# A change to a kernel

A Trainium2 kernel in raw Bass. Each change is traced through the code before it is run; then its result is given, and at the end why.

## The inputs

The reference program's inputs, by name, type and shape:

~~~text
x: float32 [16, 56, 256]
ctx_1024: float32 [16, 1500, 128]
mask_BxS2_bf1: bool [16, 1500]
L0_xattn_Wq: float32 [256, 2048]
L0_xattn_Wk: float32 [128, 1024]
L0_xattn_Wv: float32 [128, 1024]
L0_xattn_Wo: float32 [2048, 256]
L0_ffn_factors: float32 [8, 256, 256]
L0_ffn_bias: float32 [256]
L1_xattn_Wq: float32 [256, 2048]
L1_xattn_Wk: float32 [128, 2048]
L1_xattn_Wv: float32 [128, 2048]
L1_xattn_Wo: float32 [2048, 256]
L1_xattn_gq: float32 [128]
L1_xattn_gk: float32 [128]
L1_ffn_w_router: float32 [256, 16]
L1_ffn_we1: float32 [16, 256, 128]
L1_ffn_we3: float32 [16, 256, 128]
L1_ffn_we2: float32 [16, 128, 256]
L1_ffn_ws1: float32 [256, 512]
L1_ffn_ws3: float32 [256, 512]
L1_ffn_ws2: float32 [512, 256]
~~~

## The kernel

This version passes the check below. Parts that the changes do not touch are left out, as marked.

~~~python
from collections import namedtuple
from contextlib import ExitStack
import concourse.bass as bass
# ... lines 4 to 9 stand in the diff
AX = mybir.AxisListType
B, QS, D = 16, 56, 256
S, C = 1500, 128
H, HD, G0 = 16, 128, 8
KT, NT = 125, 12
QW, HALF = H * QS, H * QS // 2
TT, NTT = 112, 8
KC = D // 128
RANK, E, HS = 8, 16, 512
NEXP = E + HS // 128
# ... lines 20 to 26 stand in the diff
NG = 4
DVE_G = 3
STEPS = ["MMMMMA"] * 3 + ["MMMNNA"] * 3 + ["NNNNNA"] * 2 + ["TNNNNNA"] + ["NNNNNA"] * 3
SIDE = "".join(STEPS)
NSIDE = len(SIDE)
STEP_AT = [sum(len(x) for x in STEPS[:t]) for t in range(NT + 1)]
SIDE_V = sum(x != "A" for x in SIDE)
SIDE_A = SIDE.count("A")
assert (SIDE.count("M"), SIDE.count("N"), SIDE_A) == (QBLK * NMC, NT * DVE_G, NT) and NSIDE % 2 == 1
def need(eng, sem, value):
    if isinstance(value, int) and value <= 0:
        return
    eng.wait_ge(sem, value)
def side_number(k):
    return SIDE[:k].count(SIDE[k])
def side_done(s, batch, k):
    if SIDE[k] == "A":
        return s.side_act, SIDE_A * batch + SIDE[:k + 1].count("A")
    return s.side_dve, SIDE_V * batch + sum(x != "A" for x in SIDE[:k + 1])
def layer_norm_vector(dve, m, s):
# ... lines 47 to 52 left out
    dve.tensor_scalar(m.vareps[:, :], m.meanvar[:, :, 1], LN_EPS, None, ALU.add).then_inc(s.ln_var, 1)
    dve.wait_ge(s.ln_std, 1)
    dve.reciprocal(m.rstd[:, :], m.std[:, :]).then_inc(s.ln_rstd, 1)
    dve.wait_ge(s.ln_rstd, 1)
    for j in range(NTT):
        dve.tensor_scalar(m.xn[:, j, :], m.x[:, j, :], m.meanvar[:, j, 0:1], m.rstd[:, j:j + 1],
                          ALU.subtract, ALU.mult).then_inc(s.xn, 1)
# ... lines 60 to 63 left out
def semaphores(sem, tag, names):
    return namedtuple("Semaphores", names)(*[sem(f"{tag}_{n}") for n in names])
class Buffers:
    pass
class Banks:
    def __init__(self, jobs, sems, count=8):
        self.jobs, self.sems, self.count = jobs, sems, count
    def number(self, n):
        return sum(j[0] == self.jobs[n][0] for j in self.jobs[:n + 1])
    def wait_free(self, pe, n):
        if n >= self.count:
            pe.wait_ge(self.sems[self.jobs[n - self.count][0]], self.number(n - self.count))
def before_attention(nc, m, a, tag, sem):
    s = semaphores(sem, tag, LN_SEMAPHORES + ["ld_x", "ld_mask", "ld_const", "ld_w0", "ld_w1", "const", "ready", "on_act", "on_dve", "xnT",
                 "fold", "w_hi", "g_hi", "mcount"])
    jobs = [("act", "fold", i) for i in range(8)]
# ... lines 80 to 84 left out
    with ExitStack() as ctx:
        sb = lambda n, sh, dt: ctx.enter_context(nc.sbuf_tensor(f"{tag}_{n}", sh, dt))
# ... lines 87 to 97 left out
        def _(sp):
            sp.dma_start(wqT[:, :, :], a.wqT0).then_inc(s.ld_w0, 16)
            sp.dma_start(wkT0[:, :, :], a.wkT0).then_inc(s.ld_w0, 16)
            sp.dma_start(m.x[:, :, :], a.x).then_inc(s.ld_x, 16)
            sp.dma_start(wkT1[:, :, :], a.wkT1).then_inc(s.ld_w1, 16)
            sp.dma_start(wk1[:, :], a.wk1).then_inc(s.ld_w1, 16)
# ... lines 104 to 109 stand in the diff
            act.wait_ge(s.ld_w1, 32)
            act.activation(m.norm_hi[:, DVE_G * 512:], wk1[:, :], ACT.Copy).then_inc(s.w_hi, 1)
            for n, (who, kind, i) in enumerate(jobs):
                bank = bk[n % 8]
                if kind == "fold":
                    act.wait_ge(s.ready, n + 1)
                    act.activation(fold[:, 2 * i:2 * i + 2, :, :], bank[:, :], ACT.Copy, scale=SCALE).then_inc(s.on_act, 1)
                elif kind == "gram":
                    act.wait_ge(s.ready, n + 1)
                    act.activation(m.norm_hi[:, 512 * i:512 * i + 512], bank[:, :], ACT.Copy).then_inc(s.g_hi, 1)
                elif kind == "turn":
                    act.wait_ge(s.ready, n + 1)
                    act.activation(m.xnT[:, i // 2, HALF * (i % 2):HALF * (i % 2) + HALF], bank[:, 0:HALF],
                                   ACT.Copy).then_inc(s.on_act, 1)
                elif who == "act":
                    act.wait_ge(s.ready, n + 1)
                    h, half = i // 2, i % 2
                    act.activation(m.qs[:, 8 * half:8 * half + 8, h, :],
                                   bank[:, 0:HALF].rearrange("p (b q) -> p b q", q=QS), ACT.Copy).then_inc(s.on_act, 1)
        @block.vector
        def _(dve):
            dve.memset(m.ones[:, :], 1.0).then_inc(s.const, 1)
            dve.memset(m.ones8[:, :].bitcast(F32), 1.0).then_inc(s.const, 1)
            dve.memset(m.eps[:, :], RMS_EPS).then_inc(s.const, 1)
            dve.wait_ge(s.ld_x, 16)
            layer_norm_vector(dve, m, s)
            dve.wait_ge(s.ld_mask, 16)
            dve.tensor_scalar(m.mask_bias[:, :, :], masku[:, :, :], MASKED, -MASKED, ALU.mult, ALU.add).then_inc(s.const, 1)
            dve.tensor_copy(maskf[:, :, :], masku[:, :, :]).then_inc(s.mcount, 1)
            dve.wait_ge(s.mcount, 1)
            dve.tensor_reduce(msum[:, :], maskf[:, :, :], AX.X, ALU.add).then_inc(s.mcount, 1)
# ... lines 141 to 143 left out
            for n, (who, kind, i) in enumerate(jobs):
# ... lines 145 to 148 left out
                if kind == "gram":
                    dve.wait_ge(s.g_hi, i + 1)
                    cols = slice(512 * i, 512 * i + 512)
                    dve.tensor_tensor(m.norm_lo[:, cols], bank[:, :], m.norm_hi[:, cols].bitcast(F32),
                                      ALU.subtract).then_inc(s.on_dve, 1)
                elif kind == "valid":
                    dve.tensor_scalar(m.valid[:, :], bank[:, 0:B], 1.0, None, ALU.min).then_inc(s.on_dve, 1)
                else:
                    h, half = i // 2, i % 2
                    dve.tensor_copy(m.qs[:, 8 * half:8 * half + 8, h, :],
                                    bank[:, 0:HALF].rearrange("p (b q) -> p b q", q=QS)).then_inc(s.on_dve, 1)
        @block.tensor
        def _(pe):
            for n, (who, kind, i) in enumerate(jobs):
# ... lines 163 to 176 left out
                        last = pe.matmul(bank[:, 128 * c:128 * c + 128], wkT1[:, h, :], wkT1[:, h, :],
                                         start=True, stop=True)
                elif kind == "valid":
                    pe.wait_ge(s.mcount, 2)
                    pe.wait_ge(s.const, 1)
# ... lines 182 to 188 stand in the diff
                        last = pe.transpose(bank[:, TT * c:TT * c + TT], m.xn[:, j, 128 * (i // 2):128 * (i // 2) + 128],
                                            m.ident[0:TT, 0:TT])
                else:
                    if i == 0:
                        pe.wait_ge(s.on_act, 12)
                    h, half = i // 2, i % 2
                    for kc in range(KC):
                        last = pe.matmul(bank[:, 0:HALF], fold[:, h, kc, :], m.xnT[:, kc, HALF * half:HALF * half + HALF],
# ... lines 197 to 225 stand in the diff
            msq = sb("msq", [KT, NT, 12], F32)
            msqa = sb("msqa", [KT, NT, 4], F32)
# ... lines 228 to 238 stand in the diff
            with eng.Fori(1, B // 2 - 1) as i:
                body(2 * i, 0, True, True)
# ... lines 241 to 256 stand in the diff
            def body(b, par, nxt, nxt2):
                if nxt:
                    load_nat(b + 1, 1 - par)
                if nxt2:
                    load_land(b + 2)
                    if first:
# ... lines 263 to 272 left out
        def _(act):
            def high_parts(b, par):
                act.wait_ge(s.ld_land, 16 * (b + 1))
                need(act, s.scores, NT * (b - 1))
                act.activation(chi[par][:, :], land[:, :], ACT.Copy).then_inc(s.ctx_hi, 1)
# ... lines 278 to 286 stand in the diff
                if t == 0:
                    need(act, s.rk_pre, 2 * b)
                bank = side[(k + par) % 2]
                for c in range(4):
                    sq = bank[0:KT, 128 * c:128 * c + 128]
                    last = act.activation(sq, sq, ACT.Square, accum_out=msqa[:, t, c:c + 1])
                last.then_inc(s.side_act, 1)
            def exp(b, par, t):
                if first:
                    act.wait_ge(s.scores, NT * b + t + 1)
                    src = slots[0:KT, slot_of(par, t), :, 0:HALF]
# ... lines 298 to 311 stand in the diff
                if first:
                    act.activation(dst, psO[:, :, 0:HALF], ACT.Copy, scale=m.valid[:, bass.ds(b, 1)]).then_inc(s.o_raw, 1)
                else:
# ... lines 315 to 353 stand in the diff
                    q, v = side_done(s, b - 1, SIDE.rindex("M"))
# ... lines 355 to 377 stand in the diff
                mask_row(1)
            batches(pool, body)
        @block.vector
        def _(dve):
            def max_chunk(b, par, k):
                i = side_number(k)
                j, c = i // NMC, i % NMC
                dve.wait_ge(s.side_pe, NSIDE * b + k + 1)
                if i == 0:
                    dve.wait_ge(s.mask_row, b + 1)
                    need(dve, s.negmax, b)
                bank = side[(k + par) % 2][0:TT, 0:MC]
                dve.sem_inc(s.dve_passed, 1)
                dve.tensor_tensor_reduce(bank, bank, mrow[:, MC * c:MC * c + MC], 1.0, -3.0e38, ALU.add, ALU.max,
                                         mx[:, j, c:c + 1]).then_inc(s.side_dve, 1)
                if i == QBLK * NMC - 1:
                    q, v = side_done(s, b, k)
                    dve.wait_ge(q, v)
                    dve.tensor_reduce(negmax[:, :], mx[:, :, :], AX.X, ALU.max, negate=True).then_inc(s.negmax, 1)
            def spread_shift(b, par, k):
                dve.wait_ge(s.side_pe, NSIDE * b + k + 1)
                need(dve, s.scores, NT * (b - 1))
                src = side[(k + par) % 2][0:QBLK, 0:TT].unsqueeze(1).to_broadcast([QBLK, QBLK, TT])
                dve.tensor_tensor(shift[par][:, :].rearrange("p (j c) -> p j c", c=TT), src,
                                  m.diag[:, :].rearrange("p (j c) -> p j c", c=TT), ALU.mult).then_inc(s.side_dve, 1)
            def norms(b, par, k):
# ... lines 404 to 412 stand in the diff
                dve.wait_ge(s.side_pe, NSIDE * b + k + 1)
# ... lines 414 to 420 stand in the diff
                {"M": max_chunk, "N": norms, "T": spread_shift}[SIDE[k]](b, par, k)
            def norms_out(b):
                dve.wait_ge(s.side_dve, SIDE_V * (b + 1))
                dve.wait_ge(s.side_act, SIDE_A * (b + 1))
                dst = m.rk[:, bass.ds(b, 1), :, :].rearrange("p o t h -> p (o t) h")
                dve.tensor_scalar(dst[:, :, 0:12], msq[:, :, :], 1.0 / HD, RMS_EPS, ALU.mult, ALU.add).then_inc(s.rk_pre, 1)
                dve.tensor_scalar(dst[:, :, 12:16], msqa[:, :, :], 1.0 / HD, RMS_EPS, ALU.mult, ALU.add).then_inc(s.rk_pre, 1)
            def scale_scores(b, par, t):
                dve.wait_ge(s.scores, NT * b + t + 1)
                need(dve, s.probs, NT * b + t - 1)
                src = slots[0:KT, slot_of(par, t), :, 0:HALF].rearrange("p a (h q) -> p a h q", q=QS)
# ... lines 432 to 509 stand in the diff
                if k == 0:
                    pe.wait_ge(s.ctx_hi, b + 1)
                    pe.wait_ge(s.q_hi, b + 1)
                if k >= 2:
                    pe.wait_ge(*side_done(s, b, k - 2))
                elif not (isinstance(b, int) and b == 0):
                    pe.wait_ge(*side_done(s, b - 1, k - 2 + NSIDE))
                if kind == "M":
                    j, c = i // NMC, i % NMC
                    last = pe.matmul(bank[0:TT, 0:MC], qhi[par][:, TT * j:TT * j + TT], chi[par][:, MC * c:MC * c + MC],
                                     start=True, stop=True)
                elif kind == "T":
                    pe.wait_ge(s.negmax, b + 1)
                    last = pe.transpose(bank[0:QBLK, 0:TT], negmax[:, :], m.ident[0:TT, 0:TT])
                else:
                    t, g = (i // DVE_G, i % DVE_G) if kind == "N" else (i, DVE_G)
                    keys, cols = slice(KT * t, KT * t + KT), slice(512 * g, 512 * g + 512)
                    if kind == "A":
                        if t == 0:
                            pe.wait_ge(s.ctx_lo, b + 1)
                        pe.matmul(bank[0:KT, :], clo[par][:, keys], m.norm_hi[:, cols], start=True, stop=False)
                    pe.matmul(bank[0:KT, :], chi[par][:, keys], m.norm_lo[:, cols], start=kind == "N", stop=False)
# ... lines 532 to 558 stand in the diff
    jobs += [("dve", "out", i) for i in range(4)]
    jobs += [("act", "turn", i) for i in range(4)]
    jobs += [("dve", "ffn", j) for j in range(NTT)]
    jobs += [("act", "turn2", i) for i in range(4)]
    banks = Banks(jobs, {"act": s.on_act, "dve": s.on_dve})
    with ExitStack() as ctx:
        sb = lambda n, sh, dt: ctx.enter_context(nc.sbuf_tensor(f"{tag}_{n}", sh, dt))
# ... lines 566 to 570 left out
        fac = sb("fac", [128, KC, RANK, D], F32)
# ... lines 572 to 577 left out
        sq = [sb(f"sq{i}", [HD, HALF], F32) for i in range(2)]
        std = [sb(f"std{i}", [HD, HALF], F32) for i in range(2)]
        qn = [sb(f"qn{i}", [HD, HALF], F32) for i in range(2)]
        block = ctx.enter_context(nc.Block())
        NQ = 2 * H
        first_q = len(jobs)
# ... lines 584 to 589 stand in the diff
            sp.dma_start(wq[:, :, :], a.wq1).then_inc(s.ld_wq, 16)
            sp.dma_start(wkT[:, :, :], a.wkT1).then_inc(s.ld_wk, 16)
            sp.dma_start(gains[:, :], a.gains).then_inc(s.ld_g, 16)
        @block.scalar
        def _(act):
            for n, (who, kind, i) in enumerate(jobs):
# ... lines 596 to 603 left out
                act.wait_ge(s.ready, n + 1)
                if kind == "vo":
                    act.activation(vo[:, 2 * i:2 * i + 2, :], bank[:, :], ACT.Copy).then_inc(s.on_act, 1)
                elif kind == "outT":
                    act.activation(yT[:, i // 2, HALF * (i % 2):HALF * (i % 2) + HALF], bank[:, 0:HALF],
                                   ACT.Copy).then_inc(s.on_act, 1)
                else:
                    act.activation(m.xnT[:, i // 2, HALF * (i % 2):HALF * (i % 2) + HALF], bank[:, 0:HALF],
                                   ACT.Copy).then_inc(s.on_act, 1)
            for n in range(NQ + 3):
                if n < NQ:
                    act.wait_ge(s.q, n + 1)
                    need(act, s.ms, n - 1)
                    act.activation(sq[n % 2][:, :], bk[n % 4][:, 0:HALF], ACT.Square).then_inc(s.sq, 1)
                if 1 <= n <= NQ:
                    act.wait_ge(s.ms, n)
                    need(act, s.rinv, n - 2)
                    act.activation(std[(n - 1) % 2][:, :], bk[4 + (n - 1) % 2][:, 0:HALF], ACT.Sqrt, bias=m.eps[:, 0:1],
                                   scale=1.0 / HD).then_inc(s.std, 1)
                if n >= 3:
                    k = n - 3
                    act.wait_ge(s.qf, k + 1)
                    act.activation(m.qs[:, 8 * (k % 2):8 * (k % 2) + 8, k // 2, :],
# ... lines 627 to 632 stand in the diff
            dve.tensor_scalar(gain[:, :], gains[:, 0:1], gains[:, 1:2], SCALE, ALU.mult, ALU.mult).then_inc(s.gain, 1)
            for n, (who, kind, i) in enumerate(jobs):
                bank = bk[n % 8]
                if kind == "turn" and i == 0:
                    dve.wait_ge(s.on_dve, 4)
                    layer_norm_vector(dve, m, s1)
                    dve.wait_ge(s.ld_bias, 16)
                    dve.wait_ge(s1.xn, NTT)
                    dve.tensor_tensor(m.x[:, :, :], m.x[:, :, :], bias[:, :].unsqueeze(1).to_broadcast([TT, NTT, D]),
                                      ALU.add).then_inc(s.bias, 1)
                    dve.wait_ge(s.rk_std, 1)
                    dve.reciprocal(m.rk[:, :, :, :], m.rk[:, :, :, :]).then_inc(s.rk_inv, 1)
                if kind == "turn2" and i == 0:
                    dve.wait_ge(s.on_dve, 4 + NTT)
# ... lines 647 to 649 left out
                dve.wait_ge(s.ready, n + 1)
                if kind == "out":
                    dve.tensor_tensor(m.x[:, 2 * i:2 * i + 2, :], bank[0:TT, :].rearrange("p (j d) -> p j d", d=D),
                                      m.x[:, 2 * i:2 * i + 2, :], ALU.add).then_inc(s.on_dve, 1)
                else:
                    if i == 0:
                        dve.wait_ge(s.bias, 1)
                    dve.scalar_tensor_tensor(m.x[:, i, :], bank[0:TT, 0:D], float(RANK) ** -0.5, m.x[:, i, :],
                                             ALU.mult, ALU.add).then_inc(s.on_dve, 1)
            dve.wait_ge(s.gain, 1)
            for n in range(NQ):
                dve.wait_ge(s.std, n + 1)
                need(dve, s.qf, n - 1)
                dve.reciprocal(qn[n % 2][:, :], std[n % 2][:, :]).then_inc(s.rinv, 1)
# ... lines 664 to 725 left out
def after_attention(nc, m, a, out, tag, sem):
    s = semaphores(sem, tag, LN_SEMAPHORES + ["ld_wv", "ld_wo", "ld_r", "ready", "on_act", "on_dve", "logit", "exp", "rt", "cw", "st",
                 "ld_e0", "ld_e1", "h1", "h3", "silu", "hid", "y", "add", "cwe", "st_out"])
    jobs = [("act", "vo", i) for i in range(8)]
# ... lines 730 to 734 left out
    with ExitStack() as ctx:
        sb = lambda n, sh, dt: ctx.enter_context(nc.sbuf_tensor(f"{tag}_{n}", sh, dt))
# ... lines 737 to 864 left out
        def _(pe):
            for n, (who, kind, i) in enumerate(jobs):
# ... lines 867 to 900 left out
                last.then_inc(s.ready, 1)
            pe.wait_ge(s.logit, 2)
            def body(e, par):
# ... lines 904 to 916 left out
                for j in range(NTT):
# ... lines 918 to 920 left out
                    last = pe.matmul(bk[4 + j // 2][0:TT, D * (j % 2):D * (j % 2) + D], hid[par][:, TT * j:TT * j + TT],
                                     w[:, 512:512 + D], start=True, stop=True)
                    if j % 2 == 1:
                        last.then_inc(s.y, 1)
            experts(pe, body)
def build(nc, a, out):
    with ExitStack() as ctx:
# ... lines 928 to 954 stand in the diff
def kernel(**inputs):
    import numpy as np
    import concourse.bacc as bacc
    from concourse import mybir as _mybir
    from concourse.bass_utils import run_bass_kernel_spmd as run
# ... lines 960 to 969 left out
    arrays = {
        "x": c(i["x"].reshape(8, 112, 256).transpose(1, 0, 2)),
        "ctxT": c(ctx.transpose(2, 0, 1)),
        "ctxN": c(ctx.reshape(16, 12, 125, 128).transpose(0, 2, 1, 3)),
        "mask": c(mask),
# ... lines 975 to 980 stand in the diff
        "factors": c(i["L0_ffn_factors"].reshape(8, 2, 128, 256).transpose(2, 1, 0, 3)),
        "bias": i["L0_ffn_bias"].reshape(1, 256),
        "wq1": chunks(i["L1_xattn_Wq"]), "wkT1": heads(i["L1_xattn_Wk"], 16), "wvT1": heads(i["L1_xattn_Wv"], 16),
        "wk1": c(i["L1_xattn_Wk"][:, 1536:]),
# ... lines 985 to 997 left out
~~~

## The check

Each version is built for the chip and then run in the instruction-level simulator with its race detector on. The run must end, and the outputs must be finite and agree with the reference within bounds. A version can fail by a data race, a semaphore race, a deadlock, NaN or inf, wrong values, a read of memory that it has not written, or a refusal by the build. The simulator fills memory that was never written with NaN and refuses most reads of bytes that still belong to an earlier tile.

## Change 1, to the kernel above

~~~diff
--- before.py
+++ after.py
@@ -4,6 +4,7 @@
 from concourse import mybir
 F32 = mybir.dt.float32
 F32R = mybir.dt.float32r
+BF16 = mybir.dt.bfloat16
 U8 = mybir.dt.uint8
 ALU = mybir.AluOpType
 ACT = mybir.ActivationFunctionType
@@ -20,7 +21,7 @@
 TOPK = 4
 LN_EPS = 1e-5
 RMS_EPS = 1e-5
-MASKED = 30000.0
+MASKED = 32768.0
 SCALE = float(HD) ** -0.5
 MC, NMC = 500, 3
 QBLK = 8
@@ -104,6 +105,8 @@
             sp.dma_start(masku[:, :, :], a.mask_cols).then_inc(s.ld_mask, 16)
             sp.dma_start(m.ident[:, :], a.ident).then_inc(s.ld_const, 16)
             sp.dma_start(m.diag[:, :], a.diag).then_inc(s.ld_const, 16)
+            sp.dma_start(m.row_of[:, :, :], a.row_of).then_inc(s.ld_const, 16)
+            sp.dma_start(m.pick[:, :, :], a.pick).then_inc(s.ld_const, 16)
         @block.scalar
         def _(act):
             layer_norm_scalar(act, m, s)
@@ -182,7 +185,7 @@
                     last = pe.matmul(bank[:, 0:B], m.ones[0:KT, :], msum[:, :], start=True, stop=True)
                 elif kind == "turn":
                     if i == 0:
-                        pe.wait_ge(s.ld_const, 32)
+                        pe.wait_ge(s.ld_const, 64)
                         pe.wait_ge(s.xn, NTT)
                     for c in range(4):
                         j = 4 * (i % 2) + c
@@ -197,29 +200,33 @@
                                          start=kc == 0, stop=kc == KC - 1)
                 last.then_inc(s.ready, 1)
 def attention(nc, m, a, tag, sem, first):
-    names = ["ld_land", "ld_nat0", "ld_nat1", "ld_mask", "ctx_hi", "ctx_lo", "q_hi", "q_lo", "nat_hi", "xq", "mask_row",
-             "scores", "scaled", "probs", "pv", "acc", "den", "inv", "o_raw", "o_done", "side_pe", "side_dve",
-             "side_act", "negmax", "shift", "rk_pre", "dve_passed", "pool_passed"]
-    s = semaphores(sem, tag, names)
-    ld_nat = [s.ld_nat0, s.ld_nat1]
+    s = semaphores(sem, tag, [
+        "ld_land", "ld_nat", "ld_mask", "ctx_hi", "ctx_lo", "q_hi", "q_lo", "nat_hi", "nat_lo", "xq", "mask_row",
+        "scores", "scaled", "probs", "p_hi", "p_lo0", "p_lo1", "pv", "acc", "den", "inv", "spread", "o_raw", "o_done",
+        "side_pe", "side_dve", "side_act", "negmax", "rk_pre", "dve_passed", "pool_passed"])
     consumed = s.probs if first else s.scaled
+    LAG = 1 if first else 2
+    NP = 2 if first else 3
+    POOL_LO = NT // 2 if first else 0
     with ExitStack() as ctx:
         sb = lambda n, sh, dt: ctx.enter_context(nc.sbuf_tensor(f"{tag}_{n}", sh, dt))
         psum = lambda n, sh: ctx.enter_context(nc.psum_tensor(f"{tag}_{n}", sh, F32))
         land = sb("land", [C, S], F32)
         chi = [sb(f"chi{i}", [C, S], F32R) for i in range(2)]
         clo = [sb(f"clo{i}", [C, S], F32R) for i in range(2)]
-        nat = [sb(f"nat{i}", [KT, NT, C], F32) for i in range(2)]
+        nat = sb("nat", [KT, NT, C], F32)
+        nhi = [sb(f"nhi{i}", [KT, NT, C], F32R) for i in range(2)]
+        nlo = [sb(f"nlo{i}", [KT, NT, C], F32R) for i in range(2)]
         qhi = [sb(f"qhi{i}", [C, QW], F32R) for i in range(2)]
         qlo = [sb(f"qlo{i}", [C, QW], F32R) for i in range(2)]
-        P = [sb(f"probs{i}", [KT, QW], F32) for i in range(3)]
-        acc = [sb(f"acc{i}", [KT, QW], F32) for i in range(2)]
-        inv = sb("inv", [128, QW], F32)
+        P = [sb(f"probs{i}", [KT, QW], F32) for i in range(NP)]
+        phi = [sb(f"phi{i}", [KT, QW], F32R) for i in range(NP)]
+        plo = [sb(f"plo{i}", [KT, QW], F32R) for i in range(NP)]
+        acc = sb("acc", [KT, QW], F32)
+        inv = sb("inv", [QBLK, TT], F32)
         if first:
-            nathi = sb("nathi", [KT, NT, C], F32R)
-            xq = sb("xq", [KT, NT, C], F32)
             masku = sb("masku", [TT, S], U8)
-            mrow = sb("mrow", [TT, S], F32)
+            mrow = sb("mrow", [TT, S], BF16)
             mx = sb("mx", [TT, QBLK, NMC], F32)
             negmax = sb("negmax", [TT, QBLK], F32)
             shift = [sb(f"shift{i}", [QBLK, QW], F32R) for i in range(2)]
@@ -228,11 +235,19 @@
             side = [psum(f"side{i}", [128, 512]) for i in range(2)]
         else:
             scaled = [sb(f"scaled{i}", [KT, QW], F32) for i in range(2)]
+            norm_banks = psum("norm", [128, 2, 512])
         slots = psum("slots", [128, 2, 2, 512])
         psO = psum("psO", [128, 2, 512])
         block = ctx.enter_context(nc.Block())
         def slot_of(par, t):
-            return par if t == 0 else (par + 1 + t) % 2
+            return (par, 1 - par)[t] if first and t < 2 else (par + 1 + t) % 2 if first else t % 2
+        def norm_slot(par):
+            return slots[:, par, :, :] if first else norm_banks[:, :, :]
+        def low_done(eng, b, t):
+            if POOL_LO:
+                eng.wait_ge((s.p_lo0, s.p_lo1)[t % 2], POOL_LO * b + t // 2 + 1)
+            else:
+                eng.wait_ge(s.p_lo1, NT * b + t + 1)
         def batches(eng, body):
             body(0, 0, True, True)
             body(1, 1, True, True)
@@ -241,16 +256,20 @@
                 body(2 * i + 1, 1, True, True)
             body(B - 2, 0, True, False)
             body(B - 1, 1, False, False)
+        def ahead(b, par, t, nxt):
+            if t + LAG < NT:
+                return [(b, par, t + LAG)]
+            return [(b + 1, 1 - par, t + LAG - NT)] if nxt else []
         @block.sync
         def _(sp):
             def load_land(b):
                 need(sp, s.ctx_lo, b)
                 sp.dma_start(land[:, :], a.ctxT[:, bass.ds(b, 1), :]).then_inc(s.ld_land, 16)
             def load_nat(b, par):
-                need(sp, s.pv, NT * (b - 1))
+                need(sp, s.nat_lo, b)
                 if first:
-                    need(sp, s.xq, b - 1)
-                sp.dma_start(nat[par][:, :, :], a.ctxN[bass.ds(b, 1), :, :, :]).then_inc(ld_nat[par], 16)
+                    need(sp, s.side_dve, SIDE_V * b)
+                sp.dma_start(nat[:, :, :], a.ctxN[bass.ds(b, 1), :, :, :]).then_inc(s.ld_nat, 16)
             def load_mask(b):
                 need(sp, s.mask_row, b)
                 sp.dma_start(masku[:, :], a.mask[bass.ds(b, 1), :].to_broadcast([TT, S])).then_inc(s.ld_mask, 16)
@@ -278,9 +297,9 @@
                 act.activation(qhi[par][:, :], m.qs[:, bass.ds(b, 1), :, :].rearrange("p o h q -> p (o h q)"),
                                ACT.Copy).then_inc(s.q_hi, 1)
             def nat_high(b, par):
-                act.wait_ge(ld_nat[par], 16 * (b // 2 + 1))
-                need(act, s.xq, b)
-                act.activation(nathi[:, :, :], nat[par][:, :, :], ACT.Copy).then_inc(s.nat_hi, 1)
+                act.wait_ge(s.ld_nat, 16 * (b + 1))
+                need(act, s.pv, NT * (b - 1))
+                act.activation(nhi[par][:, :, :], nat[:, :, :], ACT.Copy).then_inc(s.nat_hi, 1)
             def norms(b, par, k):
                 t = side_number(k)
                 act.wait_ge(s.side_pe, NSIDE * b + k + 1)
@@ -298,14 +317,19 @@
                 else:
                     act.wait_ge(s.scaled, NT * b + t + 1)
                     src = scaled[t % 2][:, :].rearrange("p (a c) -> p a c", a=2)
-                need(act, s.pv, NT * b + t - 2)
-                need(act, s.acc, (NT - 1) * b + (max(1, t - 3) if t >= 3 else t - 2))
-                dst = P[t % 3][:, :].rearrange("p (a c) -> p a c", a=2)
+                need(act, s.pv, NT * b + t + 1 - NP)
+                if t >= NP:
+                    need(act, s.acc, (NT - 1) * b + max(1, t - NP))
+                else:
+                    need(act, s.acc, (NT - 1) * b + t + 1 - NP)
+                dst = P[t % NP][:, :].rearrange("p (a c) -> p a c", a=2)
                 if first:
                     bias = m.mask_bias[:, bass.ds(b, 1), t].rearrange("p o -> p o")
                     act.activation(dst, src, ACT.Exp, bias=bias).then_inc(s.probs, 1)
                 else:
                     act.activation(dst, src, ACT.Exp).then_inc(s.probs, 1)
+                act.wait_ge(s.probs, NT * b + t + 1)
+                act.activation(phi[t % NP][:, :], P[t % NP][:, :], ACT.Copy).then_inc(s.p_hi, 1)
             def values_out(b):
                 act.wait_ge(s.pv, NT * b + NT)
                 dst = m.qs[:, bass.ds(b, 1), :, :].rearrange("p o (a h) q -> p (o a) (h q)", a=2)
@@ -315,39 +339,41 @@
                     act.activation(dst, psO[:, :, 0:HALF], ACT.Copy).then_inc(s.o_raw, 1)
             def body(b, par, nxt, nxt2):
                 for t in range(NT):
-                    if t < NT - 1:
-                        exp(b, par, t + 1)
-                    else:
-                        if nxt2:
-                            high_parts(b + 2, par)
-                        if nxt:
-                            exp(b + 1, 1 - par, 0)
+                    if t == NT - LAG and nxt2:
+                        high_parts(b + 2, par)
+                    for tile in ahead(b, par, t, nxt):
+                        exp(*tile)
+                    if nxt and t == 1:
+                        nat_high(b + 1, 1 - par)
                     if first and nxt:
-                        if t == 1:
-                            nat_high(b + 1, 1 - par)
                         for k in range(STEP_AT[t], STEP_AT[t + 1]):
                             if SIDE[k] == "A":
                                 norms(b + 1, 1 - par, k)
                 values_out(b)
             high_parts(0, 0)
-            if first:
-                nat_high(0, 0)
+            nat_high(0, 0)
             act.wait_ge(s.ctx_lo, 1)
             high_parts(1, 1)
             if first:
                 for k in range(NSIDE):
                     if SIDE[k] == "A":
                         norms(0, 0, k)
-            exp(0, 0, 0)
+            for t in range(LAG):
+                exp(0, 0, t)
             batches(act, body)
         @block.gpsimd
         def _(pool):
             def low_parts(b, par):
                 pool.wait_ge(s.ctx_hi, b + 1)
                 pool.tensor_tensor(clo[par][:, :], land[:, :], chi[par][:, :].bitcast(F32), ALU.subtract).then_inc(s.ctx_lo, 1)
-                pool.wait_ge(s.q_hi, b + 1)
-                pool.tensor_tensor(qlo[par][:, :], m.qs[:, bass.ds(b, 1), :, :].rearrange("p o h q -> p (o h q)"),
-                                   qhi[par][:, :].bitcast(F32), ALU.subtract).then_inc(s.q_lo, 1)
+                if first:
+                    pool.wait_ge(s.q_hi, b + 1)
+                    pool.tensor_tensor(qlo[par][:, :], m.qs[:, bass.ds(b, 1), :, :].rearrange("p o h q -> p (o h q)"),
+                                       qhi[par][:, :].bitcast(F32), ALU.subtract).then_inc(s.q_lo, 1)
+            def nat_low(b, par):
+                pool.wait_ge(s.nat_hi, b + 1)
+                pool.tensor_tensor(nlo[par][:, :, :], nat[:, :, :], nhi[par][:, :, :].bitcast(F32),
+                                   ALU.subtract).then_inc(s.nat_lo, 1)
             def mask_row(b):
                 pool.wait_ge(s.ld_mask, 16 * (b + 1))
                 if not (isinstance(b, int) and b == 0):
@@ -355,23 +381,33 @@
                     pool.wait_ge(q, v)
                 pool.sem_inc(s.pool_passed, 1)
                 pool.tensor_scalar(mrow[:, :], masku[:, :], MASKED, -MASKED, ALU.mult, ALU.add).then_inc(s.mask_row, 1)
+            def prob_low(b, par, t):
+                pool.wait_ge(s.p_hi, NT * b + t + 1)
+                pool.tensor_tensor(plo[t % NP][:, :], P[t % NP][:, :], phi[t % NP][:, :].bitcast(F32),
+                                   ALU.subtract).then_inc(s.p_lo0, 1)
             def add(b, par, t):
                 pool.wait_ge(s.probs, NT * b + t + 1)
                 if t == 1:
-                    need(pool, s.den, b - 1)
-                    pool.tensor_tensor(acc[par][:, :], P[0][:, :], P[1][:, :], ALU.add).then_inc(s.acc, 1)
+                    need(pool, s.den, b)
+                    pool.tensor_tensor(acc[:, :], P[0][:, :], P[1][:, :], ALU.add).then_inc(s.acc, 1)
                 else:
                     pool.wait_ge(s.acc, (NT - 1) * b + t - 1)
-                    pool.tensor_tensor(acc[par][:, :], acc[par][:, :], P[t % 3][:, :], ALU.add).then_inc(s.acc, 1)
+                    pool.tensor_tensor(acc[:, :], acc[:, :], P[t % NP][:, :], ALU.add).then_inc(s.acc, 1)
             def body(b, par, nxt, nxt2):
-                for t in range(1, NT):
-                    add(b, par, t)
+                for t in range(NT):
+                    if POOL_LO and t % 2 == 0:
+                        prob_low(b, par, t)
+                    if t > 0:
+                        add(b, par, t)
+                    if t == 3 and nxt and first:
+                        nat_low(b + 1, 1 - par)
                     if t == 8 and first and nxt2:
                         mask_row(b + 2)
                 if nxt2:
                     low_parts(b + 2, par)
             low_parts(0, 0)
             if first:
+                nat_low(0, 0)
                 mask_row(0)
             low_parts(1, 1)
             if first:
@@ -404,9 +440,8 @@
                 i = side_number(k)
                 t, g = i // DVE_G, i % DVE_G
                 if i == 0:
-                    dve.wait_ge(s.nat_hi, b + 1)
-                    need(dve, s.side_dve, SIDE_V * b)
-                    dve.scalar_tensor_tensor(xq[:, :, :], nat[par][:, :, :], 2.0, nathi[:, :, :].bitcast(F32),
+                    dve.wait_ge(s.nat_lo, b + 1)
+                    dve.scalar_tensor_tensor(nat[:, :, :], nat[:, :, :], 2.0, nhi[par][:, :, :].bitcast(F32),
                                              ALU.mult, ALU.subtract).then_inc(s.xq, 1)
                     dve.wait_ge(s.xq, b + 1)
                     need(dve, s.rk_pre, 2 * b)
@@ -414,7 +449,7 @@
                 bank = side[(k + par) % 2]
                 for c in range(4):
                     u = bank[0:KT, 128 * c:128 * c + 128]
-                    last = dve.tensor_tensor_reduce(u, u, xq[:, t, :], 1.0, 0.0, ALU.mult, ALU.add,
+                    last = dve.tensor_tensor_reduce(u, u, nat[:, t, :], 1.0, 0.0, ALU.mult, ALU.add,
                                                     msq[:, t, 4 * g + c:4 * g + c + 1])
                 last.then_inc(s.side_dve, 1)
             def side_job(b, par, k):
@@ -432,78 +467,125 @@
                 rk = m.rk[:, bass.ds(b, 1), t, :].rearrange("p o (a h) -> p (o a) h", a=2).unsqueeze(3)
                 dve.tensor_tensor(scaled[t % 2][:, :].rearrange("p (a h q) -> p a h q", a=2, q=QS), src,
                                   rk.to_broadcast([KT, 2, H // 2, QS]), ALU.mult).then_inc(s.scaled, 1)
+            def prob_low(b, par, t):
+                dve.wait_ge(s.p_hi, NT * b + t + 1)
+                dve.tensor_tensor(plo[t % NP][:, :], P[t % NP][:, :], phi[t % NP][:, :].bitcast(F32),
+                                  ALU.subtract).then_inc(s.p_lo1, 1)
+            def nat_low(b, par):
+                dve.wait_ge(s.nat_hi, b + 1)
+                dve.tensor_tensor(nlo[par][:, :, :], nat[:, :, :], nhi[par][:, :, :].bitcast(F32),
+                                  ALU.subtract).then_inc(s.nat_lo, 1)
+            def query_low(b, par):
+                dve.wait_ge(s.q_hi, b + 1)
+                dve.tensor_tensor(qlo[par][:, :], m.qs[:, bass.ds(b, 1), :, :].rearrange("p o h q -> p (o h q)"),
+                                  qhi[par][:, :].bitcast(F32), ALU.subtract).then_inc(s.q_lo, 1)
+            def invert(b, par):
+                dve.wait_ge(s.den, b + 1)
+                dve.reciprocal(inv[:, :], norm_slot(par)[0:QBLK, 0, 0:TT]).then_inc(s.inv, 1)
             def normalise(b, par):
-                dve.wait_ge(s.den, b + 1)
-                need(dve, s.o_done, b)
-                dve.reciprocal(inv[:, :].rearrange("p (a c) -> p a c", a=2), slots[:, par, :, 0:HALF]).then_inc(s.inv, 1)
-                dve.wait_ge(s.inv, b + 1)
+                dve.wait_ge(s.spread, b + 1)
                 dve.wait_ge(s.o_raw, b + 1)
-                o = m.qs[:, bass.ds(b, 1), :, :].rearrange("p o h q -> p (o h q)")
-                dve.tensor_tensor(o, o, inv[:, :], ALU.mult).then_inc(s.o_done, 1)
+                o = m.qs[:, bass.ds(b, 1), :, :].rearrange("p o (a h) q -> p (o a) (h q)", a=2)
+                dve.tensor_tensor(o, norm_slot(par)[:, :, 0:HALF], o, ALU.mult).then_inc(s.o_done, 1)
             def body(b, par, nxt, nxt2):
+                start = isinstance(b, int) and b == 0
                 for t in range(NT):
                     if not first:
-                        if t < NT - 1:
-                            scale_scores(b, par, t + 1)
-                        elif nxt:
-                            scale_scores(b + 1, 1 - par, 0)
+                        for tile in ahead(b, par, t, nxt):
+                            scale_scores(*tile)
+                    if t == 0 and not start:
+                        invert(b - 1, par)
+                    if t == 1 and not start:
+                        normalise(b - 1, par)
+                    if POOL_LO:
+                        if t % 2:
+                            prob_low(b, par, t)
+                    elif t < NT - 1:
+                        prob_low(b, par, t + 1)
                     elif nxt:
+                        prob_low(b + 1, 1 - par, 0)
+                    if not first and nxt and t == 4:
+                        nat_low(b + 1, 1 - par)
+                    if first and nxt:
                         for k in range(STEP_AT[t], STEP_AT[t + 1]):
                             if SIDE[k] != "A":
                                 side_job(b + 1, 1 - par, k)
+                if not first and nxt2:
+                    query_low(b + 2, par)
                 if first and nxt:
                     norms_out(b + 1)
-                normalise(b, par)
             if first:
                 for k in range(NSIDE):
                     if SIDE[k] != "A":
                         side_job(0, 0, k)
                 norms_out(0)
             else:
-                scale_scores(0, 0, 0)
+                nat_low(0, 0)
+                query_low(0, 0)
+                query_low(1, 1)
+                for t in range(LAG):
+                    scale_scores(0, 0, t)
+                prob_low(0, 0, 0)
             batches(dve, body)
+            invert(B - 1, 0)
+            normalise(B - 1, 0)
         @block.tensor
         def _(pe):
-            def scores(b, par, t):
+            def scores_half(b, par, t, half):
                 slot = slot_of(par, t)
-                if t == 0:
-                    pe.wait_ge(s.ctx_lo, b + 1)
-                    pe.wait_ge(s.q_lo, b + 1)
-                    if first:
-                        pe.wait_ge(*side_done(s, b, SIDE.index("T")))
-                    need(pe, consumed, NT * b - 1)
-                elif t == 1:
-                    pe.wait_ge(consumed, NT * b + 1)
-                elif t == 2:
-                    need(pe, s.inv, b)
-                else:
-                    pe.wait_ge(consumed, NT * b + t - 1)
+                if half == 0:
+                    if t == 0:
+                        pe.wait_ge(s.ctx_lo, b + 1)
+                        pe.wait_ge(s.q_lo, b + 1)
+                        if first:
+                            pe.wait_ge(*side_done(s, b, SIDE.index("T")))
+                    if not first:
+                        need(pe, consumed, NT * b + t - 1)
+                    elif t < 3:
+                        need(pe, consumed, NT * b + (t - 1 if t != 2 else 2))
+                    elif t == 3:
+                        need(pe, s.o_done, b)
+                    else:
+                        pe.wait_ge(consumed, NT * b + t - 1)
                 keys = slice(KT * t, KT * t + KT)
-                for a_ in range(2):
-                    cols = slice(HALF * a_, HALF * a_ + HALF)
-                    out = slots[0:KT, slot, a_, 0:HALF]
-                    pe.matmul(out, clo[par][:, keys], qhi[par][:, cols], start=True, stop=False)
-                    pe.matmul(out, chi[par][:, keys], qlo[par][:, cols], start=False, stop=False)
-                    last = pe.matmul(out, chi[par][:, keys], qhi[par][:, cols], start=False, stop=not first)
-                    if first:
-                        last = pe.matmul(out, m.ones8[:, :], shift[par][:, cols], start=False, stop=True)
-                last.then_inc(s.scores, 1)
-            def values(b, par, t):
-                pe.wait_ge(s.probs, NT * b + t + 1)
-                if t == 0:
-                    pe.wait_ge(ld_nat[par], 16 * (b // 2 + 1))
-                    need(pe, s.o_raw, b)
-                for a_ in range(2):
-                    last = pe.matmul(psO[:, a_, 0:HALF], nat[par][:, t, :], P[t % 3][:, HALF * a_:HALF * a_ + HALF],
-                                     start=t == 0, stop=t == NT - 1)
-                last.then_inc(s.pv, 1)
+                cols = slice(HALF * half, HALF * half + HALF)
+                out = slots[0:KT, slot, half, 0:HALF]
+                pe.matmul(out, clo[par][:, keys], qhi[par][:, cols], start=True, stop=False)
+                pe.matmul(out, chi[par][:, keys], qlo[par][:, cols], start=False, stop=False)
+                last = pe.matmul(out, chi[par][:, keys], qhi[par][:, cols], start=False, stop=not first)
+                if first:
+                    last = pe.matmul(out, m.ones8[:, :], shift[par][:, cols], start=False, stop=True)
+                if half == 1:
+                    last.then_inc(s.scores, 1)
+            def values_half(b, par, t, half):
+                if half == 0:
+                    low_done(pe, b, t)
+                    pe.wait_ge(s.p_hi, NT * b + t + 1)
+                    if t == 0:
+                        pe.wait_ge(s.nat_lo, b + 1)
+                        need(pe, s.o_raw, b)
+                cols = slice(HALF * half, HALF * half + HALF)
+                out = psO[:, half, 0:HALF]
+                pe.matmul(out, nlo[par][:, t, :], phi[t % NP][:, cols], start=t == 0, stop=False)
+                pe.matmul(out, nhi[par][:, t, :], plo[t % NP][:, cols], start=False, stop=False)
+                last = pe.matmul(out, nhi[par][:, t, :], phi[t % NP][:, cols], start=False, stop=t == NT - 1)
+                if half == 1:
+                    last.then_inc(s.pv, 1)
             def sums(b, par):
                 pe.wait_ge(s.acc, (NT - 1) * (b + 1))
-                pe.wait_ge(consumed, NT * b + NT)
-                for a_ in range(2):
-                    last = pe.matmul(slots[:, par, a_, 0:HALF], m.ones[0:KT, :], acc[par][:, HALF * a_:HALF * a_ + HALF],
+                if first:
+                    pe.wait_ge(consumed, NT * B if isinstance(b, int) and b == B - 1 else NT * (b + 1) + 1)
+                need(pe, s.o_done, b)
+                for j in range(QBLK):
+                    last = pe.matmul(norm_slot(par)[0:QBLK, 0, 0:TT], m.row_of[0:KT, j, :], acc[:, TT * j:TT * j + TT],
+                                     start=j == 0, stop=j == QBLK - 1)
+                last.then_inc(s.den, 1)
+            def spread(b, par):
+                pe.wait_ge(s.inv, b + 1)
+                for j in range(QBLK):
+                    last = pe.matmul(norm_slot(par)[:, j // 4, TT * (j % 4):TT * (j % 4) + TT], m.pick[:, j, :], inv[:, :],
                                      start=True, stop=True)
-                last.then_inc(s.den, 1)
+                last.then_inc(s.spread, 1)
             def side_job(b, par, k):
                 kind, i = SIDE[k], side_number(k)
                 bank = side[(k + par) % 2]
@@ -532,27 +614,38 @@
                     last = pe.matmul(bank[0:KT, :], chi[par][:, keys], m.norm_hi[:, cols], start=False, stop=True)
                 last.then_inc(s.side_pe, 1)
             def body(b, par, nxt, nxt2):
+                start = isinstance(b, int) and b == 0
                 for t in range(NT):
-                    if t < NT - 1:
-                        scores(b, par, t + 1)
-                    elif nxt:
-                        scores(b + 1, 1 - par, 0)
-                    jobs = range(STEP_AT[t], STEP_AT[t + 1]) if first and nxt else range(0)
-                    for k in jobs[:len(jobs) // 2]:
-                        side_job(b + 1, 1 - par, k)
-                    values(b, par, t)
-                    for k in jobs[len(jobs) // 2:]:
-                        side_job(b + 1, 1 - par, k)
-                sums(b, par)
+                    jobs = list(range(STEP_AT[t], STEP_AT[t + 1])) if first and nxt else []
+                    def side_jobs(count):
+                        for k in jobs[:count]:
+                            side_job(b + 1, 1 - par, k)
+                        del jobs[:count]
+                    for half in range(2):
+                        for tile in ahead(b, par, t, nxt):
+                            scores_half(*tile, half)
+                        side_jobs(1 + half)
+                    if t == 0 and not start:
+                        sums(b - 1, par)
+                    if t == 1 and not start:
+                        spread(b - 1, par)
+                    values_half(b, par, t, 0)
+                    side_jobs(1)
+                    values_half(b, par, t, 1)
+                    side_jobs(len(jobs))
             if first:
                 for k in range(NSIDE):
                     side_job(0, 0, k)
-            scores(0, 0, 0)
+            for t in range(LAG):
+                for half in range(2):
+                    scores_half(0, 0, t, half)
             batches(pe, body)
+            sums(B - 1, 0)
+            spread(B - 1, 0)
 def between_layers(nc, m, a, tag, sem):
     s1 = semaphores(sem, tag + "1", LN_SEMAPHORES)
     s2 = semaphores(sem, tag + "2", LN_SEMAPHORES)
-    s = semaphores(sem, tag, ["ld_wv", "ld_wo", "ld_fac", "ld_bias", "ld_wq", "ld_wk", "ld_g", "ready", "on_act", "on_dve", "fac",
+    s = semaphores(sem, tag, ["ld_x", "ld_wv", "ld_wo", "ld_fac", "ld_bias", "ld_wq", "ld_wk", "ld_g", "ready", "on_act", "on_dve", "fac",
                  "gain", "rk_std", "rk_inv", "q", "sq", "ms", "std", "rinv", "qn", "qf", "q_out", "bias"])
     jobs = [("act", "vo", i) for i in range(8)]
     jobs += [("act", "outT", i) for i in range(4)]
@@ -584,6 +677,7 @@
         @block.sync
         def _(sp):
             sp.dma_start(wvT[:, :, :], a.wvT0).then_inc(s.ld_wv, 16)
+            sp.dma_start(m.x[:, :, :], a.x).then_inc(s.ld_x, 16)
             sp.dma_start(wo[:, :, :], a.wo0).then_inc(s.ld_wo, 16)
             sp.dma_start(fac[:, :, :, :], a.factors).then_inc(s.ld_fac, 16)
             sp.dma_start(bias[:, :], a.bias.to_broadcast([TT, D])).then_inc(s.ld_bias, 16)
@@ -627,6 +721,7 @@
                                    bk[6 + k % 2][:, 0:HALF].rearrange("p (b q) -> p b q", q=QS), ACT.Copy).then_inc(s.q_out, 1)
         @block.vector
         def _(dve):
+            dve.wait_ge(s.ld_x, 16)
             dve.wait_ge(s.ld_fac, 16)
             dve.tensor_reduce(fsum[:, :, :], fac[:, :, :, :].rearrange("p k r d -> p k d r"), AX.X, ALU.add).then_inc(s.fac, 1)
             dve.wait_ge(s.ld_g, 16)
@@ -928,27 +1023,33 @@
         sb = lambda n, sh, dt: ctx.enter_context(nc.sbuf_tensor(n, sh, dt))
         sem = lambda n: ctx.enter_context(nc.semaphore(n))
         m = Buffers()
-        m.x = sb("x", [TT, NTT, D], F32)
         m.qs = sb("qs", [128, B, H, QS], F32)
         m.rk = sb("rk", [KT, B, NT, H], F32)
         m.ident = sb("ident", [128, 128], F32)
         m.ones = sb("ones", [128, 128], F32)
-        m.ones8 = sb("ones8", [QBLK, KT], F32R)
-        m.diag = sb("diag", [QBLK, QW], F32)
+        m.row_of = sb("row_of", [128, QBLK, QBLK], F32)
+        m.pick = sb("pick", [QBLK, QBLK, 128], F32)
         m.eps = sb("eps", [128, 1], F32)
-        m.mask_bias = sb("mask_bias", [KT, B, NT], F32)
-        m.valid = sb("valid", [128, B], F32)
-        m.norm_hi = sb("norm_hi", [C, NG * 512], F32R)
-        m.norm_lo = sb("norm_lo", [C, NG * 512], F32R)
         def with_norm_buffers(run, *args):
             with ExitStack() as inner:
                 add = lambda n, sh: inner.enter_context(nc.sbuf_tensor(f"{args[0]}_{n}", sh, F32))
+                if run is before_attention:
+                    m.x = add("x", [TT, NTT, D])
                 m.xn, m.xnT = add("xn", [TT, NTT, D]), add("xnT", [128, KC, QW])
                 m.stats, m.meanvar = add("stats", [TT, NTT, 6]), add("meanvar", [TT, NTT, 2])
                 m.vareps, m.std, m.rstd = add("vareps", [TT, NTT]), add("std", [TT, NTT]), add("rstd", [TT, NTT])
                 run(*args[1:])
-        with_norm_buffers(before_attention, "pre", nc, m, a, "pre", sem)
-        attention(nc, m, a, "l0", sem, True)
+        with ExitStack() as only:
+            for_first = lambda n, sh, dt: only.enter_context(nc.sbuf_tensor(n, sh, dt))
+            m.ones8 = for_first("ones8", [QBLK, KT], F32R)
+            m.diag = for_first("diag", [QBLK, QW], F32)
+            m.mask_bias = for_first("mask_bias", [KT, B, NT], F32)
+            m.valid = for_first("valid", [128, B], F32)
+            m.norm_hi = for_first("norm_hi", [C, NG * 512], F32R)
+            m.norm_lo = for_first("norm_lo", [C, NG * 512], F32R)
+            with_norm_buffers(before_attention, "pre", nc, m, a, "pre", sem)
+            attention(nc, m, a, "l0", sem, True)
+        m.x = sb("x", [TT, NTT, D], F32)
         with_norm_buffers(between_layers, "mid", nc, m, a, "mid", sem)
         attention(nc, m, a, "l1", sem, False)
         with_norm_buffers(after_attention, "post", nc, m, a, out, "post", sem)
@@ -975,6 +1076,8 @@
         "mask_cols": c(mask.reshape(16, 12, 125).transpose(2, 0, 1)),
         "ident": np.eye(128, dtype=np.float32),
         "diag": np.repeat(np.eye(8, dtype=np.float32), 112, axis=1),
+        "row_of": c(np.broadcast_to(np.eye(8, dtype=np.float32), (128, 8, 8))),
+        "pick": np.repeat(np.eye(8, dtype=np.float32)[:, :, None], 128, axis=2),
         "tri": np.tril(np.ones((16, 16), np.float32), -1).reshape(1, 16, 16),
         "wqT0": heads(i["L0_xattn_Wq"], 16), "wkT0": heads(i["L0_xattn_Wk"], 8), "wvT0": heads(i["L0_xattn_Wv"], 8),
         "wo0": c(i["L0_xattn_Wo"].reshape(16, 128, 256).transpose(1, 0, 2)),
~~~

### Trace

**Step 1. Hunks in order.**
- Constants: `BF16` is new and `MASKED` becomes 32768.
- `before_attention`: two more loads on `ld_const`, into `m.row_of` and `m.pick`; the wait goes 32 to 64.
- `attention` buffers: `nat` is single; `nhi`/`nlo` double; `P`, `phi`, `plo` have `NP` copies; `acc` is single; `inv` is [8,112]; `mrow` is bf16; `xq` and `nathi` go; second layer gains `norm_banks`.
- `slot_of`, `norm_slot`, `low_done`, `ahead` are new or redone.
- Sync: `load_nat` waits on `nat_lo` and `side_dve`.
- Scalar: `nat_high` fills `nhi`; `exp` also writes `phi`.
- GpSimd: `nat_low`, `prob_low`; `qlo` only in the first layer.
- Vector: `xq` is computed in place in `nat`; `prob_low`, `invert`; `normalise` moves into the next batch's t=0 and t=1.
- - Tensor: scores and values by halves, `sums` moved into the next batch and the new `spread` placed there too, side jobs interleaved anew.
- `between_layers` reloads `m.x`; `build` scopes the first layer's buffers.

**Step 2. Space.** SBUF in the first attention, bytes per partition.
Persistent: qs 57344, rk 12288, ident 512, ones 512, row_of 256, pick 4096, eps 4, making 75012.
First-only: ones8 500, diag 3584, mask_bias 768, valid 64, norm_hi and norm_lo 16384, making 21300.
Local: land 6000, chi 12000, clo 12000, nat 6144, nhi 12288, nlo 12288, qhi 7168, qlo 7168, P/phi/plo 21504, acc 3584, inv 448, masku 1500, mrow 3000, mx 96, negmax 32, shift 7168, msq 576, msqa 192, making 113156.
The total is 209468. The Trainium skill's SBUF page gives about 208 KiB usable, so about 3,300 remain. PSUM: side 2 + slots 4 + psO 2 = 8 banks; the second layer has norm 2 + slots 4 + psO 2 = 8. Both fit.

**Step 3. New operands and names.** `mrow` holds 0 or -32768, both exact in bf16. GpSimd `prob_low` and `nat_low` touch SBUF only. `invert` and `normalise` are on Vector with one PSUM input each, which the skill's PSUM page allows. `row_of` and `pick` are loaded under `ld_const`, and `pe.wait_ge(s.ld_const, 64)` covers four loads of 16. `m.x` is re-created, loaded in the mid phase, and Vector begins with `dve.wait_ge(s.ld_x, 16)`. Nothing is refused here.

**Step 4. Slots, first layer.** For parity par: t=0 takes slot par, t=1 and t=2 take 1-par, t=3 takes par, t=11 takes par. `sums(b-1, par)` takes slot par once `consumed` reaches NT*b+1, which is exp(b,0). t=2 waits NT*b+2, which is exp(b,1), the previous user of 1-par. t=3 waits `o_done` b, after `normalise(b-1)`. t=1 waits NT*b, which is exp(b-1,11), the last user of 1-par. Every reuse is covered.

**Step 5. P, phi, plo with NP=2.** exp(b,2) waits `pv` NT*b+1 and `acc` 11b+1. values(b,0) waits for both `p_hi` and the low part, so its completion also covers the read by `prob_low`. The addition at t=1 covers P[0] and P[1]. Reuse of P[0] at exp(b+1,0) waits `acc` 11(b+1)-1, which is the addition for t=10. Ordered.

**Step 6. `nat` in place.** `load_nat(b+1)` waits `nat_lo` b+1 and `side_dve` 61(b+1), since SIDE has 24 M, 36 N and 1 T on Vector: SIDE_V is 61, SIDE_A 12, NSIDE 73. The in-place write waits `nat_lo`, after the subtraction that read `nat`. The overwrite of `nat` is closed by the `side_dve` wait.

**Step 7. body(0), first layer: does it advance?** On the tensor queue at t=0: scores(0,1) half 0, side job 0, half 1, side jobs 1 and 2, no `sums` because `start` is true, then values. Side job 2 waits `side_done(s, 1, 0)`, which is `side_dve` 61+1=62. Vector at t=0 skips `invert`, has no `prob_low` at even t, and goes straight to side job 0 of batch 1. It advances. At t=1 Vector runs `prob_low(0,1)` before jobs 6 onward; that needs exp(0,1), issued by ScalarE at t=0 from scores already issued. It advances. At t=3 `prob_low(0,3)` needs exp(0,3), which needs scores(0,3) and values(0,1), both earlier on the tensor queue. At the end `side_dve` is 122 and `den` is 0.

**Step 8. body(1), first layer: is `sums(0)` reachable?** The tensor queue at t=0 has six jobs from "MMMMMA", for batch 2. The loop
`for half in range(2): ... side_jobs(1 + half)`
issues job 0, then jobs 1 and 2, and only then comes
`if t == 0 and not start: sums(b - 1, par)`.
Job 2 meets `if k >= 2: pe.wait_ge(*side_done(s, b, k - 2))` with b=2, k=2: `side_done(s, 2, 0)`. SIDE[0] is "M", so this is `side_dve` ≥ 61*2+1 = 123.

The only incrementer of `side_dve` to 123 is Vector's `max_chunk(2, 0, 0)`. Vector's body(1) at t=0 runs first
`if t == 0 and not start: invert(b - 1, par)`,
which begins with `dve.wait_ge(s.den, b + 1)` for b=0: `den` ≥ 1. Job 0 of batch 2 comes only after it in program order. `den` is incremented only by `sums`, and `sums(0)` sits behind job 2 on the tensor queue.

So the tensor queue waits for `side_dve` 123 while it stands at 122, and Vector waits for `den` 1 while it stands at 0.

**Step 9. Can anything break the cycle?** A wait on a queue holds that queue's later instructions. The skill's reorder window on TensorE only pulls weight loads ahead and keeps matmuls in program order, so it cannot bring `sums` forward. `side_dve` could be 123 only if batch 2's job 0 had run earlier; body(0) handled batch 1 only. `side_jobs` deletes from `jobs` and its counts 1 and 2 are unconditional when six jobs exist. No other engine increments `den` or `side_dve`. The cycle stands on every schedule.

**Step 10. Remaining places.** The second layer has no side jobs, so its `jobs` list is empty and `invert` at t=0 meets `sums` directly. There `low_done` uses `p_lo1` at NT*b+t+1, filled by `prob_low(0,0,0)` in the prologue and by the loop. That layer is never reached. Lines 263 to 272 of the sync engine are left out; they hold neither `den` nor `side_dve` increments that could matter, since both belong to the compute instructions printed.

**Step 11. Weighing.** Steps 2 to 6 turned up no refusal, race or unwritten read before body(1). The fault in step 8 is certain and arrives at the first batch after batch 0: Tensor's side job 2 and Vector's `invert` wait on each other. The forecast is a deadlock.

Verdict before the run: it deadlocks (chance of passing: 3 in 100).

### Result

The version deadlocked.

~~~text
DeadlockException: Deadlock detected!
simulate(): machine quiescent with 10 timeline(s) still parked — deadlock:
  Core 0: PE waits for DVE, DVE waits for PE.
  The program has branches, so an instruction said to be still to come may never run.
  Core 0: PE is stuck at I-4809 (Matmult, kernel.py:601): l0_side_dve (Sem145) is 122 and must be >= 123. DVE I-12393 (ISA, kernel.py:427) would add 1, but comes 4 instructions after I-2652, where DVE is stuck; 243 more instructions would add to it.
  Core 0: DVE is stuck at I-2652 (Reciprocal, kernel.py:484): l0_den (Sem139) is 0 and must be >= 1. PE I-4819 (Matmult, kernel.py:580) would add 1, but comes 9 instructions after I-4809, where PE is stuck; 5 more instructions would add to it.
  Core 0: SP is stuck at I-440 (RegisterAlu, just before kernel.py:272): l0_nat_lo (Sem128) is 2 and must be >= 3. PL I-1727 (TensorTensor, kernel.py:375) would add 1, but comes 6 instructions after I-1717, where PL is stuck; 3 more instructions would add to it.
  Core 0: PL is stuck at I-1717 (TensorTensor, kernel.py:392): l0_den (Sem139) is 0 and must be >= 1. PE I-4819 (Matmult, kernel.py:580) would add 1, but comes 9 instructions after I-4809, where P
~~~

## Trying a fix

Step 8 found it: PE at `l0_side_dve` 122, needing 123, holds back `sums`; DVE waits in `invert` for `l0_den` 1. `spread` sits likewise behind job 8, while `normalise` holds job 6. Both must precede the side jobs; moving only `invert` leaves the second cycle.

~~~diff
--- before.py
+++ after.py
@@ -622,12 +622,12 @@
                             side_job(b + 1, 1 - par, k)
                         del jobs[:count]
+                    if t == 0 and not start:
+                        sums(b - 1, par)
+                    if t == 1 and not start:
+                        spread(b - 1, par)
                     for half in range(2):
                         for tile in ahead(b, par, t, nxt):
                             scores_half(*tile, half)
                         side_jobs(1 + half)
-                    if t == 0 and not start:
-                        sums(b - 1, par)
-                    if t == 1 and not start:
-                        spread(b - 1, par)
                     values_half(b, par, t, 0)
                     side_jobs(1)
~~~

`sums(b-1)` then needs only earlier additions, an earlier `o_done` and exp(b,0), whose scores were issued in the previous body. `spread` needs `invert`, which needs only `den` at that point. Slot `par` stays reserved until t=3, so the new order overwrites nothing still in use. In the second layer the separate norm banks avoid a slot conflict. The main risk is an unrelated fault in later batches or the second layer, hidden by this early stop. Chance of passing: 84 in 100.

The patched version passed the check.

The run confirms that the cycles at t=0 and t=1 are gone and shows none later; no chip ran it. The patch cures the fault but orders more than needed: in the first layer `sums` now waits for exp(b,0) before scores(b,1) is issued, an overlap given up. "Both must precede the side jobs" is too strong: they need only precede jobs 2 and 8, so a place before `side_jobs(1 + half)` in half 1 would do.

## Why change 1 failed

A wait holds its queue, so a producer must not stand behind a job whose release stands behind the consumer. The code gives both orders; the Trainium skill's TensorE page keeps MATMULs in program order and VectorE strictly FIFO, so a chip would hang too. In the kernel before the change `sums` and `normalise` both ended the body, after all the side jobs.

The trace in hindsight. Step 8 decided the case. The recounts hold: 24 M, 36 N, 1 T and 12 A make 73 jobs, 61 of them Vector's, and the attention SBUF total is 209468 bytes. Step 10 guessed at the left-out sync lines; the message shows SP only waiting on `nat_lo`. The trace missed a second cycle of the same kind at t=1, where job 8 waits for `side_dve` 128 ahead of `spread`, while Vector's job 6 follows `normalise`. No run showed that cycle alone; the patched version moves that call too, and its pass covers the later batches and the second layer in the new order. The failing version's own later batches were never reached.

To carry over. When a producer on one in-order queue and its consumer on another are moved into a loop that also interleaves paced jobs, compare the order on both queues: any job ahead of the producer must not wait for a job that stands behind the consumer.
